# A change to a kernel

A Trainium2 kernel in raw Bass. Each change is traced through the code before it is run; then its result is given, and at the end why.

## The inputs

From the reference program:

~~~python
kernel_name = 'mk_adj_resnorm_d1_adj_r2_269e8a'
_drawn_inputs = setup_inputs
def setup_inputs(seed: int=0):
    np.random.seed(seed)
    _w = jnp.asarray
    def _rec_inputs():
        import jax
        import jax.numpy as jnp
        _gk = jax.random.key(seed)
        x = -9.806e-05 + 1 * jax.random.normal(jax.random.fold_in(_gk, 1), (8192, 128), jnp.float32)
        _a = jax.random.bernoulli(jax.random.fold_in(_gk, 2), 0.000976562, (8192, 8192))
        _a = jnp.logical_or(_a, jnp.swapaxes(_a, -1, -2))
        _a = jnp.logical_or(_a, jnp.eye(8192, dtype=bool))
        _af = _a.astype(jnp.float32)
        adj = _af
        return (x, adj)
    x, adj = _rec_inputs()
    def _L0_gnn_setup():
        import jax, jax.numpy as jnp
        import numpy as np
        N, F_IN, HEADS, F_OUT = (2048, 128, 4, 32)
        DENSITY = 0.05
        key = jax.random.key(seed)
        k_x, k_adj, k_w, k_as, k_ad, k_b = jax.random.split(key, 6)
        x = jax.random.normal(k_x, (N, F_IN), dtype=jnp.float32)
        adj = (jax.random.uniform(k_adj, (N, N)) < DENSITY).astype(jnp.float32)
        adj = jnp.maximum(adj, jnp.eye(N, dtype=jnp.float32))
        weight = jax.random.normal(k_w, (HEADS * F_OUT, F_IN), dtype=jnp.float32) * 0.1
        att_src = jax.random.normal(k_as, (1, HEADS, F_OUT), dtype=jnp.float32) * 0.1
        att_dst = jax.random.normal(k_ad, (1, HEADS, F_OUT), dtype=jnp.float32) * 0.1
        bias = jax.random.normal(k_b, (HEADS * F_OUT,), dtype=jnp.float32) * 0.1
        return {'x': x, 'adj_matrix': adj, 'weight': weight, 'att_src': att_src, 'att_dst': att_dst, 'bias': bias}
    _L0_gnn_all = _L0_gnn_setup()
    _L0_gnn_in = {k: v for k, v in _L0_gnn_all.items() if k in ('weight', 'att_src', 'att_dst', 'bias')}
    del _L0_gnn_all
    return {'x': x, 'adj': adj, 'L0_gnn_weight': _L0_gnn_in['weight'], 'L0_gnn_att_src': _L0_gnn_in['att_src'], 'L0_gnn_att_dst': _L0_gnn_in['att_dst'], 'L0_gnn_bias': _L0_gnn_in['bias']}
def setup_inputs(seed=0):
    import zlib
    import numpy as np
    out = dict(_drawn_inputs(seed))
    spreads = {}
    factors = {}
    for name, (base, spread) in spreads.items():
        noise = np.random.default_rng([zlib.crc32(name.encode()), seed]).standard_normal(out[name].shape)
        drawn = base * np.exp(spread * noise) if base else spread * noise
        out[name] = jnp.asarray(drawn.astype(out[name].dtype))
    for name, factor in factors.items():
        out[name] = (out[name] * factor).astype(out[name].dtype)
    return out
~~~

## The kernel

This version passes the check below. Lines that stand in the diff are not repeated here, as marked.

~~~python
from contextlib import ExitStack
import concourse.bass as bass
from concourse import mybir
P = 128
F32 = mybir.dt.float32
FP16 = mybir.dt.float16
FP8 = mybir.dt.float8e4
U16 = mybir.dt.uint16
ALU = mybir.AluOpType
ACT = mybir.ActivationFunctionType
AX_X = mybir.AxisListType.X
EPS = 1e-5
SLOPE = 0.2
LO = 2.0 ** 11
HI_SCALE = 2.0 ** 8
STEEP = 2.0 ** 64
def gat_kernel(nc, x, xT, adj, weight, weightT, att_src, att_dst, bias, out):
    N, F = x.shape
    H, FO = att_src.shape[1], att_src.shape[2]
    assert F == P and H * FO == P and H == 4
    NT = N // P
    G = 4
    NG = NT // G
    MB = 4
    MC = MB * P
    NCH = N // MC
    W = FO + 1
# ... lines 28 to 38 stand in the diff
        def sb(name, shape, dt):
            return ctx.enter_context(nc.sbuf_tensor(name, shape, dt))
        def sem(name):
# ... lines 42 to 57 stand in the diff
        q_tmp = sb("q_tmp", [P, QT * H * W], F32)
        comb = q_tmp[:, 0:MB * H * VA // 2]
        tot = q_tmp[:, MB * H * VA // 2:MB * H * (VA // 2 + W)].rearrange(
            "p (x w) -> p x w", w=W)
        y = sb("y", [P, MB, F], F32)
# ... lines 63 to 69 stand in the diff
        d_col = sb("d_col", [P, NT, H], F32)
        d_tr = sb("d_tr", [P, 2, P], F32)
        s_max1 = sb("s_max1", [P, H], F32)
        s_max = sb("s_max", [P, H], F32)
        s_neg = sb("s_neg", [P, NT, H], F32)
        s_steep = sb("s_steep", [P, NT, H], F32)
        s_shift = sb("s_shift", [P, NT, H], F32)
        d_shift = sb("d_shift", [P, NT, H], F32)
# ... lines 78 to 95 stand in the diff
        feat_copied = sem("feat_copied")
        scores_copied = sem("scores_copied")
        d_transposed = sem("d_transposed")
        d_tr_ready = sem("d_tr_ready")
        d_stored = sem("d_stored")
        dve_step = sem("dve_step")
        max1_ready = sem("max1_ready")
# ... lines 103 to 115 stand in the diff
        masks_ready = sem("masks_ready")
        block_done = sem("block_done")
        block_free = sem("block_free")
        pool_step = sem("pool_step")
# ... lines 120 to 150 stand in the diff
            def load_scores(c, k):
                sp.dma_start(drow[:, k].rearrange("p j h m -> p (j h m)"),
                             drow_c[bass.ds(c, 1), :].to_broadcast([P, MB * H * P])).then_inc(drow_loaded[k], 16)
            def load_x(c, k):
                sp.dma_start(x_res[:, k], x_c[bass.ds(c, 1)].rearrange("a p j f -> p (a j) f")).then_inc(
                    xres_loaded[k], 16)
            def store_chunk(c):
                sp.wait_ge(out_ready, c + 1)
                sp.dma_start(out_c[bass.ds(c, 1)].rearrange("a p j f -> p (a j) f"), y_out[:]).then_inc(
                    out_stored, 16)
            for k in range(2):
                load_scores(k, k)
                load_x(k, k)
            with sp.Fori(0, NCH // 2 - 1) as i:
                for k in range(2):
                    sp.wait_ge(act_masks, NG * (2 * i + k + 1))
                    sp.wait_ge(dve_masks, NG * (2 * i + k + 1))
                    load_scores(2 * i + k + 2, k)
                    store_chunk(2 * i + k)
                    load_x(2 * i + k + 2, k)
            store_chunk(NCH - 2)
            store_chunk(NCH - 1)
            sp.wait_ge(out_stored, 16 * NCH)
        @block.gpsimd
        def _(pool):
            nc.gpsimd.memset(ident[:], 0.0).then_inc(ident_zeroed, 1)
            pool.wait_ge(ident_zeroed, 1)
# ... lines 178 to 222 stand in the diff
                nc.gpsimd.tensor_tensor(xv, xv, bias_b[:].unsqueeze(1).to_broadcast([P, MB, F]), ALU.add).then_inc(
                    pool_step, 1)
                pool.wait_ge(den_inverted, c + 1)
                yv = y[:].rearrange("p j (h f) -> p (j h) f", h=H)
                nc.gpsimd.tensor_tensor(yv, tot[:, :, 0:FO], den_inv[:].to_broadcast([P, MB * H, FO]),
# ... lines 228 to 253 stand in the diff
                act.wait_ge(projected, b + 1)
                src = psum[:, MB * (b % 2):MB * (b % 2 + 1), 0:2 * (F + 2 * H)].rearrange(
                    "p a (t f) -> p a t f", t=2)[:, :, :, 0:F]
                dst = feat[:, b * XB:(b + 1) * XB].rearrange("p (a t) h f -> p a t (h f)", t=2)
                nc.scalar.activation(dst, src, ACT.Copy).then_inc(feat_copied, 1)
# ... lines 259 to 288 stand in the diff
                    if j < MB - 1:
                        act.wait_ge(block_done, (MB - 1) * c + j + 1)
                    else:
                        act.wait_ge(slot_free, RING + NG * (c + 1))
                    if j == 0 and not first:
                        act.wait_ge(den_ready, c)
                    nc.scalar.activation(
                        stage_raw[:, j * H * VA:(j + 1) * H * VA].rearrange("p (a w) -> p a w", a=2),
                        psum[:, 2 * j:2 * j + 2, 0:2 * VA], ACT.Copy).then_inc(block_free, 1)
            def chunk(c, k, loads, tail):
                act.wait_ge(drow_loaded[k], 16 * loads)
                for g in range(NG):
# ... lines 301 to 307 stand in the diff
                chunk(2 * i + 1, 1, i + 1, True)
            copy_out(NCH - 1)
        @block.vector
        def _(dve):
            steps = [0]
            def link(ins):
# ... lines 314 to 321 stand in the diff
                dve.wait_ge(feat_copied, b + 1)
                src = psum[:, MB * (b % 2):MB * (b % 2 + 1), 0:2 * (F + 2 * H)].rearrange(
                    "p a (t f) -> p a t f", t=2)
                for k, col in enumerate((s_col, d_col)):
                    dst = col[:, b * XB:(b + 1) * XB].rearrange("p (a t) h -> p a t h", t=2)
                    last = nc.vector.tensor_copy(dst, src[:, :, :, F + k * H:F + (k + 1) * H])
                last.then_inc(scores_copied, 1)
            dve.wait_ge(scores_copied, NXB)
            nc.vector.tensor_reduce(s_max1[:], s_col[:].rearrange("p t h -> p h t"), AX_X, ALU.max).then_inc(
                max1_ready, 1)
            nc.vector.tensor_scalar(s_neg[:], s_col[:], -1.0, None, ALU.mult)
            link(nc.vector.tensor_scalar(s_steep[:], s_col[:], STEEP, None, ALU.mult))
            dve.wait_ge(d_transposed, 1)
            nc.vector.tensor_copy(d_tr[:], psum[:, 0, 0:2 * P].rearrange("p (k m) -> p k m", k=2)).then_inc(
                d_tr_ready, 1)
            dve.wait_ge(max_ready, 1)
            sm = s_max[:].unsqueeze(1).to_broadcast([P, NT, H])
            nc.vector.tensor_tensor(s_shift[:], s_col[:], sm, ALU.subtract)
            link(nc.vector.tensor_tensor(d_shift[:], d_col[:], sm, ALU.add))
            nc.vector.tensor_scalar(ab_arg[:, :, :, 0], d_shift[:], 1.0 - SLOPE, 0.0, ALU.mult, ALU.min)
# ... lines 342 to 388 stand in the diff
                nc.vector.reciprocal(den_inv[:], tot[:, :, FO:W]).then_inc(den_inverted, 1)
            def stats(c):
                dve.wait_ge(y_ready, c + 1)
                for j in range(MB):
                    last = nc.vector.bn_stats(bn[:, j], y[:, j])
                last.then_inc(bn_done, 1)
                dve.wait_ge(bn_done, c + 1)
                dve.sem_inc(passed["dve"], 1)
                for j in range(MB):
                    last = nc.vector.bn_aggr(mv[:, j], bn[:, j])
                last.then_inc(mv_ready, 1)
            def chunk(c, k, loads, tail):
# ... lines 401 to 435 stand in the diff
            pe.wait_ge(feat_copied, NXB)
            pe.wait_ge(scores_copied, NXB)
            for k in range(2):
                last = nc.tensor.matmul(psum[:, 0, k * P:(k + 1) * P],
                                        d_col[:, k * NT // 2:(k + 1) * NT // 2].rearrange("p t h -> p (t h)"),
                                        ident[:], start=True, stop=True, skip_group_check=True)
            last.then_inc(d_transposed, 1)
            pe.wait_ge(d_tr_ready, 1)
            pe.sem_inc(block_free, MB)
            with pe.Fori(0, NCH) as c:
                for g in range(NG):
# ... lines 447 to 454 stand in the diff
                            pe.sem_inc(passed["pe"], 1)
                        js = slice(j * P, (j + 1) * P)
                        for t in range(G):
                            n = g * G + t
                            first, final = n == 0, n == NT - 1
                            for h in range(H):
                                o = (h % 2) * VA
                                nc.tensor.matmul(psum[:, 2 * j + h // 2, o:o + VA], masks[:, r, h, t, js],
                                                 vals_am[:, n, h, :], start=first and h % 2 == 0, stop=False,
# ... lines 464 to 470 stand in the diff
                    last.then_inc(slot_free, 1)
    return nc
_INS = ['x', 'xT', 'adj', 'L0_gnn_weight', 'weightT', 'L0_gnn_att_src', 'L0_gnn_att_dst', 'L0_gnn_bias']
def kernel(**inputs):
    import numpy as _np
    import concourse.bacc as _bacc
    from concourse import mybir as _mybir
    from concourse.bass_utils import run_bass_kernel_spmd as _run
    laid = {k: _np.asarray(v) for k, v in inputs.items()}
    laid['xT'] = laid['x'].T
    laid['weightT'] = laid['L0_gnn_weight'].T
    nc = _bacc.Bacc("TRN2", target_bir_lowering=False, num_devices=1)
    arrays, args = {}, []
    for name in _INS:
        a = _np.ascontiguousarray(laid[name])
        arrays[f"in_{name}_dram"] = a
        args.append(nc.dram_tensor(f"in_{name}_dram", a.shape, _mybir.dt.from_np(a.dtype), kind="ExternalInput").ap())
    out = nc.dram_tensor("out_dram", laid['x'].shape, _mybir.dt.float32, kind="ExternalOutput").ap()
    gat_kernel(nc, *args, out)
    r = _run(nc, [arrays], core_ids=[0])
    return r.results[0]["out_dram"]
~~~

## The check

Each version is built for the chip and then run in the instruction-level simulator with its race detector on. The run must end, and the outputs must be finite and agree with the reference within bounds. A version can fail by a data race, a semaphore race, a deadlock, NaN or inf, wrong values, a read of memory that it has not written, or a refusal by the build. The simulator fills memory that was never written with NaN and refuses most reads of bytes that still belong to an earlier tile.

## Change 1, to the kernel above

~~~diff
--- before.py
+++ after.py
@@ -28,11 +28,16 @@
     VA = 4 * W
     VQ = 2 * W
     RING = 4
+    UNIT = 2
+    AU = 4
+    UPC = NG // UNIT
     SPLIT = 2
+    EXTRA = (1, 3, 6, 9, 12, 14)
     XB = 8
     NXB = NT // XB
     NQ = 4
     QT = NT // NQ
+    GPQ = NG // NQ
     assert QT * H * W == MB * H * VA
     scratch = nc.dram_tensor("dst_scores_dram", (NT, H, P), F32, kind="Internal").ap()
     with ExitStack() as ctx:
@@ -42,16 +47,17 @@
             return ctx.enter_context(nc.semaphore(name))
         passed = {name: sem(f"passed_{name}") for name in ("act", "dve", "pe")}
         psum = ctx.enter_context(nc.psum_tensor("psum", [P, 2 * MB, 512], F32))
-        vals_am = sb("vals_am", [P, NT, H, VA], FP16)
+        vals_am_raw = sb("vals_am", [P, NT * H * VA // 2], F32)
+        vals_am = vals_am_raw[:].bitcast(FP16).rearrange("p (t h w) -> p t h w", t=NT, h=H)
+        xt_sb = vals_am_raw[:, 0:N]
         vals_a = sb("vals_a", [P, NT, H, VQ], FP16)
         masks_raw = sb("masks_raw", [P, RING * H * G * MC // 4], F32)
         masks = masks_raw[:].bitcast(FP8).rearrange("p (r h t m) -> p r h t m", r=RING, h=H, t=G)
         masks16 = masks_raw[:].bitcast(U16).rearrange("p (r h x) -> p r h x", r=RING, h=H)
         feat = masks_raw[:].rearrange("p (t h f) -> p t h f", t=NT, h=H)
-        adj8 = sb("adj8", [P, RING, G, MC], FP8)
-        adj16 = adj8[:].rearrange("p r t m -> p r (t m)").bitcast(U16)
+        adj8 = sb("adj8", [P, AU, UNIT, G, MC], FP8)
+        adj16 = adj8[:].rearrange("p a u t m -> p a u (t m)").bitcast(U16)
         drow = sb("drow", [P, 2, MB, H, P], F32)
-        xt_sb = sb("xt_sb", [P, 2, XB * P], F32)
         x_res = sb("x_res", [P, 2, MB, F], F32)
         stage_raw = sb("stage_raw", [P, MB * H * VA], F32)
         parts = stage_raw[:].rearrange("p (g s k w) -> p g s k w", g=MB * H, s=2, k=2)
@@ -63,7 +69,9 @@
         y_out = sb("y_out", [P, MB, F], F32)
         w_nat = sb("w_nat", [P, F], F32)
         w_ext = sb("w_ext", [P, F + 2 * H], F32)
-        att_diag = sb("att_diag", [P, 2 * H], F32)
+        att_col = sb("att_col", [P, 2], F32)
+        head_rows = sb("head_rows", [P, H], F32)
+        att_diag = sb("att_diag", [P, 2, H], F32)
         bias_b = sb("bias_b", [P, F], F32)
         ident = sb("ident", [P, P], F32)
         s_col = sb("s_col", [P, NT, H], F32)
@@ -78,18 +86,19 @@
         p_exp = sb("p_exp", [P, NT, H], F32)
         q_exp = sb("q_exp", [P, NT, H], F32)
         ab_arg = sb("ab_arg", [P, NT, H, 2], F32)
-        ab = sb("ab", [P, NT, H, 2], F32)
+        ab = sb("ab", [P, NT, H, 2, 2], F32)
         den_inv = sb("den_inv", [P, MB * H, 1], F32)
         bn = sb("bn", [P, MB, 6], F32)
         mv = sb("mv", [P, MB, 2], F32)
         rstd = sb("rstd", [P, MB, 1], F32)
         half = sb("half", [P, MB, 1], F32)
         params_loaded = sem("params_loaded")
-        att_zeroed = sem("att_zeroed")
         att_loaded = sem("att_loaded")
-        xt_loaded = [sem(f"xt_loaded{i}") for i in range(2)]
+        att_ready = sem("att_ready")
+        xt_loaded = [sem(f"xt_loaded{i}") for i in range(NXB)]
         ident_zeroed = sem("ident_zeroed")
         ident_ready = sem("ident_ready")
+        bias_loaded = sem("bias_loaded")
         att_proj = sem("att_proj")
         w_ext_ready = sem("w_ext_ready")
         projected = sem("projected")
@@ -103,13 +112,15 @@
         max_ready = sem("max_ready")
         exp_args = sem("exp_args")
         exps_ready = sem("exps_ready")
-        products = sem("products")
+        exps_scaled = sem("exps_scaled")
+        p_products = sem("p_products")
+        q_products = sem("q_products")
         his_ready = sem("his_ready")
         los_ready = sem("los_ready")
         vals_ready = sem("vals_ready")
         drow_loaded = [sem(f"drow_loaded{i}") for i in range(2)]
         xres_loaded = [sem(f"xres_loaded{i}") for i in range(2)]
-        adj_loaded = [sem(f"adj_loaded{i}") for i in range(RING)]
+        adj_loaded = [sem(f"adj_loaded{i}") for i in range(AU)]
         slot_free = sem("slot_free")
         act_masks = sem("act_masks")
         dve_masks = sem("dve_masks")
@@ -120,31 +131,34 @@
         den_ready = sem("den_ready")
         den_inverted = sem("den_inverted")
         y_ready = sem("y_ready")
+        var_ready = sem("var_ready")
+        rstd_ready = sem("rstd_ready")
         bn_done = sem("bn_done")
         mv_ready = sem("mv_ready")
         out_ready = sem("out_ready")
         out_stored = sem("out_stored")
         xT_b = xT.rearrange("f (b n) -> b f n", b=NXB)
-        adj_g = adj.rearrange("(g t p) m -> g p t m", g=NG, t=G)
+        adj_u = adj.rearrange("(u t p) m -> u p t m", u=UPC, t=UNIT * G)
         x_c = x.rearrange("(c j p) f -> c p j f", c=NCH, j=MB)
         out_c = out.rearrange("(c j p) f -> c p j f", c=NCH, j=MB)
         drow_c = scratch.rearrange("(c j) h p -> c (j h p)", c=NCH)
+        def times_head_factor(engine, tmp, h, e, tiles, done):
+            ev = e[:, tiles].rearrange("p t h -> p (t h)").unsqueeze(2)
+            tv = tmp[:].rearrange("p (x w) -> p x w", w=W)
+            engine.tensor_tensor(tv[:, :, 0:FO], h[:, tiles].rearrange("p t h f -> p (t h) f"),
+                                 ev.to_broadcast([P, QT * H, FO]), ALU.mult).then_inc(done, 1)
+            engine.tensor_copy(tv[:, :, FO:W], ev).then_inc(done, 1)
         block = ctx.enter_context(nc.Block())
         @block.sync
         def _(sp):
+            for k, att in enumerate((att_src, att_dst)):
+                sp.dma_start(att_col[:, k:k + 1], att.rearrange("a h f -> (h f) a")).then_inc(att_loaded, 16)
             sp.dma_start(w_nat[:], weight).then_inc(params_loaded, 16)
             sp.dma_start(w_ext[:, 0:F], weightT).then_inc(params_loaded, 16)
+            for b in range(NXB):
+                sp.dma_start(xt_sb[:, b * XB * P:(b + 1) * XB * P], xT_b[b]).then_inc(xt_loaded[b], 16)
             sp.dma_start(bias_b[:], bias.rearrange("(a f) -> a f", a=1).to_broadcast([P, F])).then_inc(
-                params_loaded, 16)
-            sp.wait_ge(att_zeroed, 1)
-            for k, att in enumerate((att_src, att_dst)):
-                for h in range(H):
-                    sp.dma_start(att_diag[h * FO:(h + 1) * FO, k * H + h:k * H + h + 1],
-                                 att[0, h, :].rearrange("(f a) -> f a", a=1)).then_inc(att_loaded, 16)
-            for b in range(NXB):
-                if b >= 2:
-                    sp.wait_ge(projected, b - 1)
-                sp.dma_start(xt_sb[:, b % 2, :], xT_b[b]).then_inc(xt_loaded[b % 2], 16)
+                bias_loaded, 16)
             sp.wait_ge(d_tr_ready, 1)
             sp.dma_start(scratch.rearrange("(k t) h p -> (t h) k p", k=2), d_tr[:]).then_inc(d_stored, 16)
             sp.wait_ge(d_stored, 16)
@@ -178,45 +192,30 @@
             nc.gpsimd.affine_select(out=ident[:], in_=ident[:], compare_op=ALU.not_equal, fill=1.0, base=0,
                                     pattern=[[-1, P]], channel_multiplier=1).then_inc(ident_ready, 1)
             nc.gpsimd.memset(half[:], -0.5).then_inc(pool_step, 1)
-            def load_adj(c, g):
-                pool.wait_ge(slot_free, NG * c + g + 1)
-                pool.dma_start(adj8[:, g % RING],
-                               adj_g[g][:, :, c * MC:(c + 1) * MC]).then_inc(adj_loaded[g % RING], 16)
-            def bank_pairs(ap):
-                return ap.rearrange("p g s k w -> p (g s) k w")
-            STEPS = 7
+            def load_adj(u):
+                if u >= AU:
+                    pool.wait_ge(slot_free, RING + UNIT * (u - AU + 1))
+                pool.dma_start(adj8[:, u % AU].rearrange("p u t m -> p (u t) m"),
+                               adj_u[u % UPC][:, :, (u // UPC) * MC:(u // UPC + 1) * MC]).then_inc(
+                                   adj_loaded[u % AU], 16)
+            STEPS = 8
             def combine(c):
                 n = 1 + STEPS * c
                 pool.wait_ge(block_free, MB * (c + 2))
-                pv = bank_pairs(parts)
-                cv = comb.rearrange("p (x w) -> p x w", w=W)
-                nc.gpsimd.tensor_scalar(pv[:, :, 1, :], pv[:, :, 1, :], 1.0 / LO, None, ALU.mult).then_inc(pool_step, 1)
+                sums = stage_raw[:].rearrange("p (x w) -> p x w", w=W)
+                abv = ab[:, c * MB:(c + 1) * MB].rearrange("p j h s k -> p (j h s k)").unsqueeze(2)
+                nc.gpsimd.tensor_tensor(sums, sums, abv.to_broadcast([P, 4 * MB * H, W]), ALU.mult).then_inc(
+                    pool_step, 1)
                 pool.wait_ge(pool_step, n + 1)
-                nc.gpsimd.tensor_tensor(cv, pv[:, :, 0, :], pv[:, :, 1, :], ALU.add).then_inc(pool_step, 1)
+                hl = stage_raw[:].rearrange("p (x k w) -> p x k w", k=2, w=W)
+                nc.gpsimd.tensor_tensor(comb.rearrange("p (x w) -> p x w", w=W), hl[:, :, 0], hl[:, :, 1],
+                                        ALU.add).then_inc(pool_step, 1)
                 pool.wait_ge(pool_step, n + 2)
             def total(c):
-                n = 1 + STEPS * c
-                cv = comb.rearrange("p (x w) -> p x w", w=W)
-                abv = ab[:, bass.ts(c, MB)].rearrange("p j h s -> p (j h s)").unsqueeze(2)
-                nc.gpsimd.tensor_tensor(cv, cv, abv.to_broadcast([P, 2 * MB * H, W]), ALU.mult).then_inc(pool_step, 1)
-                pool.wait_ge(pool_step, n + 3)
                 c2 = comb.rearrange("p (x s w) -> p x s w", s=2, w=W)
                 nc.gpsimd.tensor_tensor(tot, c2[:, :, 0], c2[:, :, 1], ALU.add).then_inc(den_ready, 1)
-            def normalise(c):
-                n = 6 + STEPS * c
-                pool.wait_ge(mv_ready, c + 1)
-                nc.gpsimd.tensor_scalar(rstd[:], mv[:, :, 1:2], EPS, None, ALU.add).then_inc(pool_step, 1)
-                pool.wait_ge(pool_step, n + 1)
-                nc.gpsimd.tensor_tensor(rstd[:], rstd[:], half[:], ALU.pow).then_inc(pool_step, 1)
-                pool.wait_ge(pool_step, n + 2)
-                if c:
-                    pool.wait_ge(out_stored, 16 * c)
-                for j in range(MB):
-                    last = nc.gpsimd.tensor_scalar(y_out[:, j], y[:, j], mv[:, j, 0:1], rstd[:, j],
-                                                   ALU.subtract, ALU.mult)
-                last.then_inc(out_ready, 1)
             def residual(c):
-                n = 4 + STEPS * c
+                n = 3 + STEPS * c
                 k = c % 2
                 pool.wait_ge(xres_loaded[k], 16 * (c // 2 + 1))
                 xv = x_res[:, k]
@@ -228,26 +227,52 @@
                                         ALU.mult).then_inc(pool_step, 1)
                 pool.wait_ge(pool_step, n + 2)
                 nc.gpsimd.tensor_tensor(y[:], y[:], xv, ALU.add).then_inc(y_ready, 1)
+            def inverse_std(c):
+                n = 5 + STEPS * c
+                pool.wait_ge(mv_ready, c + 1)
+                nc.gpsimd.tensor_scalar(rstd[:], mv[:, :, 1:2], EPS, None, ALU.add).then_inc(pool_step, 1)
+                pool.wait_ge(pool_step, n + 1)
+                nc.gpsimd.tensor_tensor(rstd[:], rstd[:], half[:], ALU.pow).then_inc(rstd_ready, 1)
+            def normalise(c):
+                n = 6 + STEPS * c
+                inverse_std(c)
+                nc.gpsimd.tensor_tensor(y[:], y[:], mv[:, :, 0:1].to_broadcast([P, MB, F]), ALU.subtract).then_inc(
+                    pool_step, 1)
+                pool.wait_ge(pool_step, n + 1)
+                pool.wait_ge(rstd_ready, c + 1)
+                if c:
+                    pool.wait_ge(out_stored, 16 * c)
+                nc.gpsimd.tensor_tensor(y_out[:], y[:], rstd[:].to_broadcast([P, MB, F]), ALU.mult).then_inc(
+                    out_ready, 1)
+                pool.sem_inc(pool_step, STEPS - 6)
             def chunk(c):
-                for g in range(NG):
-                    load_adj(c, g)
-                    if c and g == 6:
+                for u in range(UPC):
+                    if c or u >= AU:
+                        load_adj(c * UPC + u)
+                    if c and u == 3:
                         combine(c - 1)
-                    if c and g == 7:
                         total(c - 1)
-                    if c and g == 8:
+                    if c and u == 4:
                         residual(c - 1)
-                    if c and g == 11:
+                    if c and u == 6:
                         normalise(c - 1)
+            for u in range(AU):
+                load_adj(u)
             pool.wait_ge(max1_ready, 1)
             nc.gpsimd.partition_all_reduce(s_max[:], s_max1[:], P, bass.bass_isa.ReduceOp.max).then_inc(max_ready, 1)
-            pool.wait_ge(params_loaded, 48)
+            for q in range(NQ):
+                tiles = slice(q * QT, (q + 1) * QT)
+                if q == 0:
+                    pool.wait_ge(exps_scaled, 1)
+                    pool.wait_ge(feat_copied, NXB)
+                else:
+                    pool.wait_ge(his_ready, 2 * q)
+                    pool.wait_ge(los_ready, 2 * q)
+                times_head_factor(nc.gpsimd, q_tmp, feat, q_exp, tiles, q_products)
+            pool.wait_ge(bias_loaded, 16)
             for c in range(NCH):
                 chunk(c)
-            combine(NCH - 1)
-            total(NCH - 1)
-            residual(NCH - 1)
-            normalise(NCH - 1)
+            inverse_std(NCH - 1)
         @block.scalar
         def _(act):
             for b in range(NXB):
@@ -259,30 +284,32 @@
             act.wait_ge(exp_args, 1)
             nc.scalar.activation(p_exp[:], s_shift[:], ACT.Exp)
             nc.scalar.activation(q_exp[:], s_shift[:], ACT.Exp, scale=SLOPE)
-            nc.scalar.activation(ab[:], ab_arg[:], ACT.Exp).then_inc(exps_ready, 1)
-            for q in range(NQ):
+            nc.scalar.activation(ab[:, :, :, :, 0], ab_arg[:], ACT.Exp).then_inc(exps_ready, 1)
+            def high_parts(q):
                 va = vals_am[:, q * QT:(q + 1) * QT].rearrange("p t h w -> p (t h) w")
                 vq = vals_a[:, q * QT:(q + 1) * QT].rearrange("p t h w -> p (t h) w")
                 pt = stage_raw[:].rearrange("p (x w) -> p x w", w=W)
                 qt = q_tmp[:].rearrange("p (x w) -> p x w", w=W)
-                act.wait_ge(products, 2 * q + 1)
+                act.wait_ge(p_products, 2 * (q + 1))
                 nc.scalar.activation(va[:, :, 0:W], pt, ACT.Copy, scale=1.0 / LO).then_inc(his_ready, 1)
-                act.wait_ge(products, 2 * q + 2)
+                act.wait_ge(q_products, 2 * (q + 1))
+                nc.scalar.activation(va[:, :, 2 * W:3 * W], qt, ACT.Copy, scale=-1.0 / LO)
                 nc.scalar.activation(vq[:, :, 0:W], qt, ACT.Copy, scale=1.0 / LO).then_inc(his_ready, 1)
-                nc.scalar.activation(va[:, :, 2 * W:3 * W], qt, ACT.Copy, scale=-1.0 / LO)
-                act.wait_ge(los_ready, 2 * q + 2)
+            def negated_low(q):
+                va = vals_am[:, q * QT:(q + 1) * QT].rearrange("p t h w -> p (t h) w")
+                vq = vals_a[:, q * QT:(q + 1) * QT].rearrange("p t h w -> p (t h) w")
+                act.wait_ge(los_ready, 2 * (q + 1))
                 nc.scalar.activation(va[:, :, 3 * W:4 * W], vq[:, :, W:2 * W], ACT.Copy, scale=-1.0).then_inc(
                     vals_ready, 1)
-            act.wait_ge(los_ready, 2 * NQ)
             def compare(c, k, g):
                 act.wait_ge(slot_free, NG * c + g + 1)
                 act.sem_inc(passed["act"], 1)
-                for h in range(SPLIT):
-                    for t in range(G):
-                        n = g * G + t
-                        last = nc.scalar.activation(
-                            masks[:, g % RING, h, t, :].rearrange("p (j m) -> p j m", j=MB), drow[:, k, :, h, :],
-                            ACT.Sigmoid, scale=STEEP, bias=s_steep[:, n, h:h + 1], saturate=False)
+                heads = [(h, t) for h in range(SPLIT) for t in range(G)] + [(SPLIT, 0)] * (g in EXTRA)
+                for h, t in heads:
+                    n = g * G + t
+                    last = nc.scalar.activation(
+                        masks[:, g % RING, h, t, :].rearrange("p (j m) -> p j m", j=MB), drow[:, k, :, h, :],
+                        ACT.Sigmoid, scale=STEEP, bias=s_steep[:, n, h:h + 1], saturate=False)
                 last.then_inc(act_masks, 1)
             def copy_out(c, first=False):
                 for j in range(MB):
@@ -301,7 +328,16 @@
                     compare(c, k, g)
                     if g == 2 and tail:
                         copy_out(c - 1, first=tail == "first")
-            chunk(0, 0, 1, False)
+            high_parts(0)
+            act.wait_ge(drow_loaded[0], 16)
+            for g in range(NG):
+                if g < NQ:
+                    compare(0, 0, g)
+                    negated_low(g)
+                    if g + 1 < NQ:
+                        high_parts(g + 1)
+                else:
+                    compare(0, 0, g)
             chunk(1, 1, 1, "first")
             with act.Fori(1, NCH // 2) as i:
                 chunk(2 * i, 0, i + 1, True)
@@ -314,8 +350,14 @@
                 steps[0] += 1
                 ins.then_inc(dve_step, 1)
                 dve.wait_ge(dve_step, steps[0])
-            nc.vector.memset(att_diag[:], 0.0).then_inc(att_zeroed, 1)
-            dve.wait_ge(params_loaded, 48)
+            link(nc.vector.memset(head_rows[:], 0.0))
+            for h in range(H):
+                link(nc.vector.memset(head_rows[h * FO:(h + 1) * FO, h:h + 1], 1.0))
+            dve.wait_ge(att_loaded, 32)
+            nc.vector.tensor_tensor(att_diag[:], att_col[:].unsqueeze(2).to_broadcast([P, 2, H]),
+                                    head_rows[:].unsqueeze(1).to_broadcast([P, 2, H]), ALU.mult).then_inc(
+                                        att_ready, 1)
+            dve.wait_ge(params_loaded, 32)
             dve.wait_ge(att_proj, 1)
             nc.vector.tensor_copy(w_ext[:, F:F + 2 * H], psum[:, 2 * MB - 1, 0:2 * H]).then_inc(w_ext_ready, 1)
             for b in range(NXB):
@@ -342,47 +384,44 @@
             nc.vector.tensor_scalar(ab_arg[:, :, :, 1], d_shift[:], SLOPE - 1.0, 0.0, ALU.mult, ALU.min).then_inc(
                 exp_args, 1)
             dve.wait_ge(exps_ready, 1)
-            nc.vector.tensor_scalar(p_exp[:], p_exp[:], HI_SCALE * LO, None, ALU.mult)
-            link(nc.vector.tensor_scalar(q_exp[:], q_exp[:], HI_SCALE * LO, None, ALU.mult))
+            nc.vector.tensor_scalar(q_exp[:], q_exp[:], HI_SCALE * LO, None, ALU.mult).then_inc(exps_scaled, 1)
+            link(nc.vector.tensor_scalar(p_exp[:], p_exp[:], HI_SCALE * LO, None, ALU.mult))
+            nc.vector.tensor_scalar(ab[:, :, :, :, 1], ab[:, :, :, :, 0], 1.0 / LO, None, ALU.mult)
             dve.wait_ge(feat_copied, NXB)
-            for q in range(NQ):
-                tiles = slice(q * QT, (q + 1) * QT)
-                va = vals_am[:, tiles].rearrange("p t h w -> p (t h) w")
-                vq = vals_a[:, tiles].rearrange("p t h w -> p (t h) w")
-                hv = feat[:, tiles].rearrange("p t h f -> p (t h) f")
+            def p_of(q):
+                if q:
+                    dve.wait_ge(his_ready, 2 * q)
+                    dve.wait_ge(los_ready, 2 * q)
+                times_head_factor(nc.vector, stage_raw, feat, p_exp, slice(q * QT, (q + 1) * QT), p_products)
+            def low_parts(q):
+                va = vals_am[:, q * QT:(q + 1) * QT].rearrange("p t h w -> p (t h) w")
+                vq = vals_a[:, q * QT:(q + 1) * QT].rearrange("p t h w -> p (t h) w")
                 pt = stage_raw[:].rearrange("p (x w) -> p x w", w=W)
                 qt = q_tmp[:].rearrange("p (x w) -> p x w", w=W)
-                if q:
-                    dve.wait_ge(vals_ready, q)
-                    dve.wait_ge(los_ready, 2 * q)
-                for tmp, e in ((pt, p_exp), (qt, q_exp)):
-                    ev = e[:, tiles].rearrange("p t h -> p (t h)").unsqueeze(2)
-                    nc.vector.tensor_tensor(tmp[:, :, 0:FO], hv, ev.to_broadcast([P, QT * H, FO]), ALU.mult)
-                    nc.vector.tensor_copy(tmp[:, :, FO:W], ev).then_inc(products, 1)
-                for r, (tmp, v) in enumerate(((pt, va), (qt, vq))):
+                for r, (tmp, v, made) in enumerate(((pt, va, p_products), (qt, vq, q_products))):
+                    dve.wait_ge(made, 2 * (q + 1))
                     dve.wait_ge(his_ready, 2 * q + r + 1)
-                    dve.wait_ge(products, 2 * q + r + 1)
                     nc.vector.scalar_tensor_tensor(out=v[:, :, W:2 * W], in0=v[:, :, 0:W], scalar=-LO, in1=tmp,
                                                    op0=ALU.mult, op1=ALU.add).then_inc(los_ready, 1)
-            dve.wait_ge(los_ready, 2 * NQ)
             def masks_of(c, k, g):
                 r = g % RING
                 dve.wait_ge(slot_free, NG * c + g + 1)
                 dve.sem_inc(passed["dve"], 1)
                 for h in range(SPLIT, H):
-                    for t in range(G):
+                    for t in range(int(h == SPLIT and g in EXTRA), G):
                         n = g * G + t
                         last = nc.vector.tensor_scalar(
                             masks[:, r, h, t, :].rearrange("p (j m) -> p j m", j=MB), drow[:, k, :, h, :],
                             s_neg[:, n, h:h + 1], None, ALU.is_gt, saturate=False)
                 last.then_inc(dve_masks, 1)
-            def and_adj(c, g, loads):
+            def and_adj(c, g):
                 r = g % RING
-                dve.wait_ge(adj_loaded[r], 16 * loads)
+                u = g // UNIT
+                dve.wait_ge(adj_loaded[u % AU], 16 * ((UPC // AU) * c + u // AU + 1))
                 for lo, hi, done in ((0, SPLIT, act_masks), (SPLIT, H, dve_masks)):
                     dve.wait_ge(done, NG * c + g + 1)
                     m = masks16[:, r, lo:hi]
-                    a = adj16[:, r].unsqueeze(1).to_broadcast([P, hi - lo, G * MC // 2])
+                    a = adj16[:, u % AU, g % UNIT].unsqueeze(1).to_broadcast([P, hi - lo, G * MC // 2])
                     nc.vector.tensor_tensor(m, m, a, ALU.bitwise_and).then_inc(masks_ready, 1)
             def invert(c):
                 dve.wait_ge(den_ready, c + 1)
@@ -401,35 +440,76 @@
                 dve.wait_ge(drow_loaded[k], 16 * loads)
                 for g in range(NG):
                     masks_of(c, k, g)
-                    and_adj(c, g, (NG // RING) * c + g // RING + 1)
-                    if tail and g == 8:
+                    and_adj(c, g)
+                    if tail and g == 9:
                         invert(c - 1)
-                    if tail and g == 10:
+                    if tail and g == 11:
                         stats(c - 1)
-            chunk(0, 0, 1, False)
-            chunk(1, 1, 1, "first")
+            p_of(0)
+            dve.wait_ge(drow_loaded[0], 16)
+            for g in range(NG):
+                if g < NQ:
+                    dve.wait_ge(p_products, 2 * (g + 1))
+                    dve.wait_ge(q_products, 2 * (g + 1))
+                    masks_of(0, 0, g)
+                    low_parts(g)
+                    and_adj(0, g)
+                    if g + 1 < NQ:
+                        p_of(g + 1)
+                else:
+                    masks_of(0, 0, g)
+                    and_adj(0, g)
+            chunk(1, 1, 1, True)
             with dve.Fori(1, NCH // 2) as i:
                 chunk(2 * i, 0, i + 1, True)
                 chunk(2 * i + 1, 1, i + 1, True)
-            invert(NCH - 1)
-            stats(NCH - 1)
+            e = NCH - 1
+            last_sums = stage_raw[:].rearrange("p (j x k w) -> p j x k w", j=MB, k=2, w=W)
+            cj = q_tmp[:, 0:2 * H * W].rearrange("p (x w) -> p x w", w=W)
+            c2 = q_tmp[:, 0:2 * H * W].rearrange("p (x s w) -> p x s w", s=2, w=W)
+            tj = tot[:, 0:H]
+            dve.wait_ge(xres_loaded[e % 2], 16 * NCH // 2)
+            dve.wait_ge(y_ready, e)
+            dve.wait_ge(out_stored, 16 * e)
+            link(nc.vector.tensor_tensor(x_res[:, e % 2], x_res[:, e % 2],
+                                         bias_b[:].unsqueeze(1).to_broadcast([P, MB, F]), ALU.add))
+            for j in range(MB):
+                dve.wait_ge(block_free, MB * NCH + j + 1)
+                abj = ab[:, MB * e + j].rearrange("p h s k -> p (h s) k")[:, :, 0:1]
+                link(nc.vector.scalar_tensor_tensor(out=cj, in0=last_sums[:, j, :, 1], scalar=1.0 / LO,
+                                                    in1=last_sums[:, j, :, 0], op0=ALU.mult, op1=ALU.add))
+                link(nc.vector.tensor_tensor(cj, cj, abj.to_broadcast([P, 2 * H, W]), ALU.mult))
+                link(nc.vector.tensor_tensor(tj, c2[:, :, 0], c2[:, :, 1], ALU.add))
+                link(nc.vector.reciprocal(den_inv[:, 0:H], tj[:, :, FO:W]))
+                link(nc.vector.tensor_tensor(y[:, j].rearrange("p (h f) -> p h f", h=H), tj[:, :, 0:FO],
+                                             den_inv[:, 0:H].to_broadcast([P, H, FO]), ALU.mult))
+                link(nc.vector.tensor_tensor(y[:, j], y[:, j], x_res[:, e % 2, j], ALU.add))
+                link(nc.vector.bn_stats(bn[:, j], y[:, j]))
+                last = nc.vector.bn_aggr(mv[:, j], bn[:, j])
+            last.then_inc(mv_ready, 1)
+            dve.wait_ge(mv_ready, NCH)
+            dve.wait_ge(rstd_ready, NCH)
+            for j in range(MB):
+                last = nc.vector.tensor_scalar(y_out[:, j], y[:, j], mv[:, j, 0:1], rstd[:, j],
+                                               ALU.subtract, ALU.mult)
+            last.then_inc(out_ready, 1)
         @block.tensor
         def _(pe):
             pe.sem_inc(slot_free, RING)
-            pe.wait_ge(params_loaded, 48)
-            pe.wait_ge(att_loaded, 16 * 2 * H)
-            nc.tensor.matmul(psum[:, 2 * MB - 1, 0:2 * H], w_nat[:], att_diag[:], start=True, stop=True).then_inc(
+            pe.wait_ge(params_loaded, 32)
+            pe.wait_ge(att_ready, 1)
+            nc.tensor.matmul(psum[:, 2 * MB - 1, 0:2 * H], w_nat[:], att_diag[:].rearrange("p k h -> p (k h)"), start=True, stop=True).then_inc(
                 att_proj, 1)
             pe.wait_ge(w_ext_ready, 1)
             for b in range(NXB):
-                pe.wait_ge(xt_loaded[b % 2], 16 * (b // 2 + 1))
+                pe.wait_ge(xt_loaded[b], 16)
                 if b >= 2:
                     pe.wait_ge(feat_copied, b - 1)
                     pe.wait_ge(scores_copied, b - 1)
                 for i in range(XB):
                     o = (i % 2) * (F + 2 * H)
                     last = nc.tensor.matmul(psum[:, MB * (b % 2) + i // 2, o:o + F + 2 * H],
-                                            xt_sb[:, b % 2, i * P:(i + 1) * P], w_ext[:], start=True, stop=True,
+                                            xt_sb[:, (b * XB + i) * P:(b * XB + i + 1) * P], w_ext[:], start=True, stop=True,
                                             skip_group_check=True)
                 last.then_inc(projected, 1)
             pe.wait_ge(ident_ready, 1)
@@ -447,8 +527,8 @@
                     r = g % RING
                     pe.wait_ge(masks_ready, 2 * (NG * c + g + 1))
                     pe.sem_inc(passed["pe"], 1)
-                    if g % (NG // NQ) == 0:
-                        pe.wait_ge(vals_ready, g // (NG // NQ) + 1)
+                    if g % GPQ == 0:
+                        pe.wait_ge(vals_ready, g // GPQ + 1)
                     for j in range(MB):
                         if g == 0:
                             pe.wait_ge(block_free, MB * c + j + 1)
@@ -464,7 +544,7 @@
                                                  skip_group_check=True)
                             for a in range(2):
                                 o = psum[:, 2 * j + a, 0:2 * VA].rearrange("p (h w) -> p h w", h=2)[:, :, VQ:VA]
-                                last = nc.tensor.matmul(o, adj8[:, r, t, js], vals_a[:, n, 2 * a:2 * a + 2, :],
+                                last = nc.tensor.matmul(o, adj8[:, g // UNIT % AU, g % UNIT, t, js], vals_a[:, n, 2 * a:2 * a + 2, :],
                                                         start=False, stop=final, skip_group_check=True)
                         if g == NG - 1 and j < MB - 1:
                             last.then_inc(block_done, 1)
~~~

### Trace

1. The diff in order.
- Constants UNIT=2, AU=4, UPC=8, EXTRA, GPQ=4.
- `xt_sb` becomes a view of `vals_am_raw`; `adj8` holds four two-group units; `att_col`, `head_rows` and a wider `ab` are added.
- New semaphores: `att_ready`, `bias_loaded`, `exps_scaled`, `p_products`, `q_products`, `var_ready`, `rstd_ready`, one `xt_loaded` per block, AU of `adj_loaded`.
- SP: load order changes.
- Pool: loading by unit, STEPS 7 to 8, new `combine`, `inverse_std` and `normalise`; it makes the q products, and its tail is only `inverse_std(NCH - 1)`.
- ACT: `high_parts` and `negated_low` interleave with chunk 0, plus an extra mask in EXTRA groups.
- DVE: attention diagonal, products, chunk 0, last-chunk tail.
- PE: new waits and indices.

2. Shapes: N=8192, NT=64, NG=16, NCH=16, W=33, VA=132, QT=16. Space per partition: vals_am 67584, vals_a 33792, masks_raw 32768, adj8 16384, drow 16384, x_res 4096, stage_raw 8448, q_tmp 8448, y and y_out 4096. These give 192000. The parameter tiles and ident add 2136, s_col/d_col/d_tr 3072, maxima 32, the four score tensors 4096, p_exp/q_exp 2048, ab_arg 2048, ab 4096, small ones 224. The total is 209752 against about 212992 (208 KiB in the Trainium skill's SBUF page). It fits.

3. Does `xt_sb` (8192 floats of 16896) get overwritten while PE reads it? `vals_am` is first written in `high_parts(0)`, after ACT waited `projected` for all eight blocks. That wait closes it.

4. Diagonal: `head_rows` memsets start at partitions 0, 32, 64, 96, each linked. `att_loaded` 32 covers two DMAs. The product gives att_diag[p,k,h], flattened to k*4+h, the former column order. PE waits `att_ready`. Closed.

5. `feat` shares bytes with `masks`. Feature quarter q is 16*128*4 = 8192 B, and mask slot r is 4*4*512 = 8192 B, so the two coincide. Can group g in chunk 0 overwrite unread features? ACT runs `high_parts(g)` first, which waits for `p_products` and `q_products` at 2(g+1). DVE waits on the same values before `masks_of(0, 0, g)`. Both readers of quarter g have ended. Closed.

6. Reuse of the temporaries: `p_of(1)` and Pool's q=1 wait `his_ready` 2 and `los_ready` 2. The negated q copy on ACT precedes the copy that raises `his_ready`, on a strict FIFO. No cycle: ACT's compare(0) precedes `negated_low(0)`; beyond the products already waited for, DVE's `low_parts(0)` needs only `his_ready` 1 and 2; `and_adj(0)` needs `act_masks` 1; `p_of(1)` follows and feeds `high_parts(1)`. At q=3 the same holds with 8 products.

7. Adjacency: u=4 waits slot_free 4+2(1)=6, so groups 0 and 1 are freed. u=8 waits 14, for groups 8 and 9, which is unit 4 in the same slot. DVE waits 16*(2c+u//4+1), and slot u%4 is filled twice a chunk. Chunk 15, u=7 waits 16*32, matching 32 loads. Closed.

8. EXTRA groups: ACT writes head 2, tile 0, and DVE starts at tile 1. The second AND covers head 2; `and_adj` waits `act_masks` before its first AND on the same queue, so that byte range is ready too.

9. Mid-chunk order: `combine(c-1)` sits after unit 3, and needs the copy-out at ACT g=2. `residual` sits after unit 4 and needs `invert` at DVE g=9, which uses unit 4, already issued. `normalise` sits after unit 6 and needs `stats` at g=11, which uses unit 5. No cycle here.

10. Arithmetic: stage_raw is (j h s k w), 64*33=2112 floats. `ab` with k=1 holds ab/LO, written by DVE before its `los_ready` increments, and `block_free` comes from ACT after it waited `los_ready` 8. Products and sums agree.

11. Does `pool_step` keep step with its bases? The half memset gives 1. For c=0: combine adds 2 (n=1, waits 2 and 3); total raises only `den_ready`; residual adds 2 (n=3, waits 5 in all); inverse_std adds 1 (n=5, waits 6); normalise adds 1 (n=6, waits 7), then `pool.sem_inc(pool_step, STEPS - 6)` adds 2, giving 9 = 1+8*1. For c=7 the start is 57 and the end 65. For c=14 the start is 113 and the end 121.

12. Now the last call. `chunk(15)` runs the Pool steps for c=14 only, so `pool_step` is 121 after it. The tail is `inverse_std(NCH - 1)`, with n = 5+8*15 = 125. It waits `mv_ready` 16, does the add with `.then_inc(pool_step, 1)`, reaching 122, and then executes `pool.wait_ge(pool_step, n + 1)`, that is 126. The four increments of combine(15) and residual(15) are missing, since those calls were removed and DVE does the work.

13. Could another engine supply four more? The DVE tail uses `link`, which raises `dve_step`, then `mv_ready` and `out_ready`. No ACT, PE or SP line printed increments `pool_step`. The catch-up `sem_inc` is inside `normalise`, which the tail does not call. Nothing after the wait on Pool can raise it.

14. Consequence: the pow that raises `rstd_ready` to 16 is behind that wait. DVE stops at `dve.wait_ge(rstd_ready, NCH)` with 15, so `out_ready` stays at 15. SP's `store_chunk(NCH - 1)` waits for 16 forever.

15. Rest of the DVE tail: `block_free` 64+j+1 matches 4 from PE plus 60 from fifteen copy-outs; `out_stored` 240 covers y_out and y reuse; `xres_loaded[1]` 128 is eight loads. These are sound and reach `mv_ready` 16, so Pool does arrive at the bad wait.

16. Weighing: the overlays and counts before the tail close on printed waits. The 122 against 126 shortfall occurs on every schedule, at the end of the run. The forecast is a hang.

Verdict before the run: it deadlocks (chance of passing: 3 in 100).

### Result

The version deadlocked.

~~~text
DeadlockException: Deadlock detected!
simulate(): machine quiescent with 10 timeline(s) still parked — deadlock:
  The program has branches, so an instruction said to be still to come may never run.
  Core 0: PL is stuck at I-743 (TensorTensor, kernel.py:235): pool_step (Sem150) is 122 and must be >= 126. Everything found on this core that adds to it has run; PL I-741 (TensorScalarPtr, kernel.py:233) is the last in program order.
  Core 0: PE is stuck at I-4630 (EventSemaphore): barrier_Pool_Activation_PE_DVE_SP_release (Sem97) is 0 and must be >= 1. PL I-4637 (EventSemaphore) would add 4, but comes 4 instructions after I-743, where PL is stuck.
  Core 0: ACT is stuck at I-4628 (EventSemaphore, just after kernel.py:322): barrier_Pool_Activation_PE_DVE_SP_release (Sem97) is 0 and must be >= 1. PL I-4637 (EventSemaphore) would add 4, but comes 4 instructions after I-743, where PL is stuck.
  Core 0: SP is stuck at I-130 (DMACopy, kernel.py:173): out_ready (Sem158) is 15 and must be >= 16. DVE I-2860 (TensorScalarPtr, kernel.py:493) would add 1, but comes 3 instructions after I-2857, where DVE is stuck.
  Core 0: DVE is stuck a
~~~

## Trying a fix

Step 12 found this fault. Pool's I-743 is the `ALU.pow` of `inverse_std(NCH - 1)`, with `pool_step` at 122 against 126. The repair supplies the 4 steps that the tail no longer takes, directly before the call, so `n` and every mid-loop call stay as they are.

~~~diff
--- before.py
+++ after.py
@@ -273,4 +273,5 @@
             for c in range(NCH):
                 chunk(c)
+            pool.sem_inc(pool_step, 4)
             inverse_std(NCH - 1)
         @block.scalar
~~~

After `chunk(15)` the count is 121; the added 4 give 125, and the EPS add gives 126, exactly what the pow waits for, so the wait still covers the add. All earlier increments were already waited for or precede it on Pool. `rstd_ready` then reaches 16 and `out_ready` 16. The risk is a hidden fault in the final `y_out` writes, the last store or the values, none of which the hang let the check judge; their printed waits look complete. Chance of passing: 88 in 100.

The patched version passed the check.

The run confirms that the padded count closes the hang, and that the last stores and all outputs then meet the bounds; the patched version was not run on a chip. The patch cures the fault: 125 before the EPS add leaves the wait for 126 still dependent on that add. No overlap and no part of the change is given up. The literal 4 must follow any change to the increments of `combine` or `residual`.

## Why change 1 failed

The deciding rule, from code and message: a wait for at least a count needs increments that are really issued, and a base computed from `STEPS * c` holds only where as many increments as it counts have been issued. Before the change, Pool itself ran `combine`, `total`, `residual` and `normalise` for the last chunk, so base and count agreed. A chip (not run) would hang too, since the Trainium skill's page on debugging hangs names unsatisfiable semaphore waits as a cause.

The trace in hindsight. The forecast of a hang was right. Steps 11 and 12 decided it, and steps 13 and 14 are borne out: the message settles the doubt whether an unprinted line adds to `pool_step`. The run reached the tail, so no earlier deadlock in chunk 0 or the middle chunks came first. The patched version's pass shows that the hang hid no second fault that the check finds, which supports what steps 10 and 15 say of the arithmetic and of the DVE tail.

To carry over. When an iteration is peeled off and part of its work moves to another engine, recount the semaphore on the old engine at the peeled call: a base formula written for the full iteration may include increments that are no longer issued.
